# Loading the expert input tiles by transposing DMA: slot layout, semaphores and issue schedule of `xe`

A Trainium2 kernel in raw Bass, reviewed for correctness before it was run.

## The reference

~~~python
import numpy as np
import jax
import jax.numpy as jnp
def _softmax(x, axis=-1):
    return jax.nn.softmax(x, axis=axis)
def _gelu(x):
    return jax.nn.gelu(x, approximate=True)
def _silu(x):
    return jax.nn.silu(x)
def _sigmoid(x):
    return jax.nn.sigmoid(x)
def _layernorm(x, axis=-1, eps=1e-05):
    m = jnp.mean(x, axis=axis, keepdims=True)
    v = jnp.var(x, axis=axis, keepdims=True)
    return (x - m) / jnp.sqrt(v + eps)
def _scatter_add(tgt, idx, src, axis=0):
    return tgt.at[idx].add(src)
def _segment_sum(src, seg, n):
    return jax.ops.segment_sum(src, seg, n)
kernel_name = 'mk_cond_resid_d2_seqx_r4_e851e7'
def setup_inputs(seed: int=0):
    np.random.seed(seed)
    _w = jnp.asarray
    def _rec_inputs():
        import jax
        import jax.numpy as jnp
        _rk = jax.random.key(seed)
        x = -0.0002928 + 1 * jax.random.normal(jax.random.fold_in(_rk, 1), (32, 256, 256), jnp.float32)
        _lenS = 256 - jax.random.randint(jax.random.fold_in(_rk, 7), (32,), 0, max(1, 256 // 4) + 1, jnp.int32)
        _lenS2 = 256 - jax.random.randint(jax.random.fold_in(_rk, 8), (32,), 0, max(1, 256 // 4) + 1, jnp.int32)
        cond_1024 = 0.0061147 + 1.02565 * jax.random.normal(jax.random.fold_in(_rk, 11), (32, 256), jnp.float32)
        return (x, cond_1024)
    x, cond_1024 = _rec_inputs()
    def _L0_cond_setup():
        import jax, jax.numpy as jnp
        import numpy as np
        D, HS, HE, E, K = (256, 512, 256, 8, 2)
        B, T = (4, 256)
        N_SHARED = 1
        key = jax.random.key(seed)
        ks = jax.random.split(key, 9)
        g = lambda k, shape, s: jax.random.normal(k, shape, jnp.float32) * s
        return {'x': g(ks[0], (B, T, D), 1.0), 't_emb': g(ks[1], (B, D), 1.0), 'router_W': g(ks[2], (2 * D, E), 0.01), 'router_bias': jnp.zeros((E,), jnp.float32), 'w1': g(ks[3], (D, HS), 0.02), 'w3': g(ks[4], (D, HS), 0.02), 'w2': g(ks[5], (HS, D), 0.02), 'W1e': g(ks[6], (E, D, HE), 0.02), 'W2e': g(ks[7], (E, HE, D), 0.02)}
    _L0_cond_all = _L0_cond_setup()
    _L0_cond_in = {k: v for k, v in _L0_cond_all.items() if k in ('router_W', 'router_bias', 'w1', 'w3', 'w2', 'W1e', 'W2e')}
    del _L0_cond_all
    def _L1_cond_setup():
        import jax, jax.numpy as jnp
        import numpy as np
        LATENT = 256
        key = jax.random.key(seed)
        k1, k2, k3, k4 = jax.random.split(key, 4)
        B, T, D = (64, 128, LATENT)
        h_t = jax.random.normal(k1, (B, D), dtype=jnp.float32)
        z = jax.random.normal(k2, (B, T, D), dtype=jnp.float32)
        bound = 1.0 / np.sqrt(2 * D)
        W = jax.random.uniform(k3, (D, 2 * D), minval=-bound, maxval=bound, dtype=jnp.float32)
        b = jax.random.uniform(k4, (D,), minval=-bound, maxval=bound, dtype=jnp.float32)
        alpha = jnp.full((D,), 0.1, dtype=jnp.float32)
        return {'h_t': h_t, 'z': z, 'W': W, 'b': b, 'alpha': alpha}
    _L1_cond_all = _L1_cond_setup()
    _L1_cond_in = {k: v for k, v in _L1_cond_all.items() if k in ('W', 'b', 'alpha')}
    del _L1_cond_all
    return {'x': x, 'cond_1024': cond_1024, 'L0_cond_router_W': _L0_cond_in['router_W'], 'L0_cond_router_bias': _L0_cond_in['router_bias'], 'L0_cond_w1': _L0_cond_in['w1'], 'L0_cond_w3': _L0_cond_in['w3'], 'L0_cond_w2': _L0_cond_in['w2'], 'L0_cond_W1e': _L0_cond_in['W1e'], 'L0_cond_W2e': _L0_cond_in['W2e'], 'L1_cond_W': _L1_cond_in['W'], 'L1_cond_b': _L1_cond_in['b'], 'L1_cond_alpha': _L1_cond_in['alpha']}
def reference(x, cond_1024, L0_cond_router_W, L0_cond_router_bias, L0_cond_w1, L0_cond_w3, L0_cond_w2, L0_cond_W1e, L0_cond_W2e, L1_cond_W, L1_cond_b, L1_cond_alpha):
    import jax
    import jax.numpy as jnp
    def _L0_cond_ref(x, t_emb, router_W, router_bias, w1, w3, w2, W1e, W2e):
        import jax, jax.numpy as jnp
        import numpy as np
        D, HS, HE, E, K = (256, 512, 256, 8, 2)
        B, T = (4, 256)
        N_SHARED = 1
        Bb, Tt, C = x.shape
        xf = x.reshape(-1, C)
        tf = jnp.broadcast_to(t_emb[:, None, :], (Bb, Tt, C)).reshape(-1, C)
        N = xf.shape[0]
        shared = jax.nn.silu(xf @ w1) * (xf @ w3) @ w2
        s = jax.nn.sigmoid((jnp.concatenate([xf, tf], axis=-1) @ router_W).astype(jnp.float32))
        sel_scores = s + router_bias
        _, topk_idx = jax.lax.top_k(sel_scores, K)
        s_sel = jnp.take_along_axis(s, topk_idx, axis=1)
        denom = s_sel.sum(axis=1, keepdims=True)
        gates = jnp.where(denom > 1e-09, s_sel / (denom + 1e-09), 1.0 / K).astype(x.dtype)
        combine = jnp.zeros((N, E), x.dtype).at[jnp.arange(N)[:, None], topk_idx].add(gates)
        h = jax.nn.gelu(jnp.einsum('nc,ech->enh', xf, W1e), approximate=False)
        y = jnp.einsum('enh,ehc->enc', h, W2e)
        routed = jnp.einsum('ne,enc->nc', combine, y)
        return ((shared + routed) / (N_SHARED + K)).reshape(Bb, Tt, C)
    def _L1_cond_ref(h_t, z, W, b, alpha):
        import jax, jax.numpy as jnp
        import numpy as np
        LATENT = 256
        D = h_t.shape[-1]
        Wh = W[:, :D]
        Wz = W[:, D:]
        leak = 1.0 - alpha
        def step(h, z_t):
            gate = jax.nn.sigmoid(h @ Wh.T + z_t @ Wz.T + b)
            h_new = jnp.tanh(h * leak + gate * z_t)
            return (h_new, h_new)
        _, hs = jax.lax.scan(step, h_t, jnp.swapaxes(z, 0, 1))
        return jnp.swapaxes(hs, 0, 1)
    x = x + _L0_cond_ref(x, cond_1024, L0_cond_router_W, L0_cond_router_bias, L0_cond_w1, L0_cond_w3, L0_cond_w2, L0_cond_W1e, L0_cond_W2e)
    x = x + _L1_cond_ref(cond_1024, x, L1_cond_W, L1_cond_b, L1_cond_alpha)
    return x
_drawn_inputs = setup_inputs
def setup_inputs(seed=0):
    import zlib
    import numpy as np
    out = dict(_drawn_inputs(seed))
    spreads = {'L0_cond_router_bias': (0.0, 0.548), 'L1_cond_alpha': (0.10000000149011612, 0.6)}
    factors = {'L0_cond_router_W': 7.679,
     'L0_cond_w1': 7.038,
     'L0_cond_w3': 6.938,
     'L0_cond_w2': 6.949,
     'L0_cond_W1e': 4.391,
     'L0_cond_W2e': 4.18,
     'L1_cond_b': 47.419}
    for name, (base, spread) in spreads.items():
        noise = np.random.default_rng([zlib.crc32(name.encode()), seed]).standard_normal(out[name].shape)
        drawn = base * np.exp(spread * noise) if base else spread * noise
        out[name] = jnp.asarray(drawn.astype(out[name].dtype))
    for name, factor in factors.items():
        out[name] = (out[name] * factor).astype(out[name].dtype)
    return out
~~~

## The kernel before

This version passed the check below.

Parts that the change does not touch are left out, as marked.

~~~python
from contextlib import ExitStack
from itertools import count
import concourse.bass as bass
from concourse import mybir
F32 = mybir.dt.float32
F16 = mybir.dt.float16
I32 = mybir.dt.int32
ALU = mybir.AluOpType
ACT = mybir.ActivationFunctionType
AX_X = mybir.AxisListType.X
P = 128
TOPK = 2
N_SHARED = 1
EXPERT, SHARED, DRAIN = "expert", "shared", "drain"
SECTIONS = (12, 12, 12, 12, 12, 4)
GROUP = 4
N_DRAIN = 18
DOWN_LAG = 2
class Unit:
    def __init__(self, i, kind, n, k, nth, run):
        self.i, self.kind, self.n, self.k, self.nth, self.run = i, kind, n, k, nth, run
NS = len(SECTIONS)
PAIRS = [_j + 4 for _j in SECTIONS]
TILE0 = [sum(SECTIONS[:_n]) for _n in range(NS + 1)]
PAIR0 = [sum(PAIRS[:_n]) for _n in range(NS + 1)]
ORDER = ((SHARED, 0, 0, 12), (SHARED, 1, 0, 4), (EXPERT, 0, 0, 16), (SHARED, 1, 4, 12), (EXPERT, 1, 0, 16),
         (SHARED, 2, 0, 8), (EXPERT, 2, 0, 16), (SHARED, 2, 8, 12), (EXPERT, 3, 0, 16), (SHARED, 3, 0, 12),
         (EXPERT, 4, 0, 16), (SHARED, 4, 0, 12), (EXPERT, 5, 0, 8), (SHARED, 5, 0, 4))
UNITS = []
FIRST_PAIR = []
FIRST_SHARED = []
# ... lines 32 to 39 left out
N_UNITS = len(UNITS)
PAIR_UNIT = [_u.i for _u in UNITS if _u.kind == EXPERT]
UNITS += [Unit(N_UNITS + _k, DRAIN, NS, _k, _k, _k) for _k in range(N_DRAIN)]
def section_of(tile):
    return max(n for n in range(NS) if TILE0[n] <= tile)
def follows(n):
    return n > 0 and FIRST_PAIR[n] == FIRST_PAIR[n - 1] + PAIRS[n - 1]
N_GROUPS = TILE0[NS] // GROUP
AHEAD = [True] * N_GROUPS
FINISH = [FIRST_SHARED[_q] + GROUP for _q in range(N_GROUPS)]
for _q, _u in enumerate((37, 40, 43, 61, 64, 67, 83, 86, 89, 104, 107, 111, 132, 135, 138, 151)):
    FINISH[_q] = _u
AT_ONCE = (15,)
SUM_AT = {_q: [FINISH[_q] + 2 - (_q in AT_ONCE), FINISH[_q] + 3 - (_q in AT_ONCE)] for _q in range(N_GROUPS) if AHEAD[_q]}
PREP_UNIT = dict(zip(range(N_GROUPS), (-1, -1, 1, 3, 16, 17, 20, 30, 31, 40, 52, 53, 76, 78, 85, 106)))
LOGITS_UNIT = [2, 9, 34, 56, 90, 111]
RANKS_AFTER = [2, 3, 3, 4, 4, 4]
NEXT_LEAD = 5
ZERO_AT = 9
SCATTER_AT = [[_f + _j * _a // _b for _j in range(_n)] for _n, _f, _a, _b in zip(
    SECTIONS, (7, 18, 39, 63, 96, 118), (1, 1, 1, 1, 2, 1), (2, 1, 1, 1, 3, 1))]
GATHER_AT = [[_f + _j * _a // _b for _j in range(_n)] for _n, _f, _a, _b in zip(
    SECTIONS, (34, 58, 80, 100, 128, 148), (1, 1, 1, 1, 1, 1), (2, 2, 2, 2, 2, 2))]
STEP, HIGH, FILL = "step", "high", "fill"
GATE, STATE = "gate", "state"
MIX, REST = "mix", "rest"
Z = "z"
SCATTER_STEP = {
# ... lines 68 to 72 left out
GATHER_STEP = {
# ... lines 74 to 77 left out
OUT_AT = {
# ... lines 79 to 82 left out
PE_AT = {
# ... lines 84 to 208 left out
ACT_AT = {
# ... lines 210 to 329 left out
DVE_AT = {
# ... lines 331 to 444 left out
OUT, LOGITS, RANKS, SUM = "out", "logits", "ranks", "sum"
MISC = {_u + 1: (OUT, _c) for _u, _c in OUT_AT.items()}
for _u, _item in ([(LOGITS_UNIT[_n], (LOGITS, _n)) for _n in range(NS)]
                  + [(LOGITS_UNIT[_n] + RANKS_AFTER[_n], (RANKS, _n)) for _n in range(NS)]
                  + [(_u, (SUM, (_q, _kc))) for _q in SUM_AT for _kc, _u in enumerate(SUM_AT[_q])]):
    assert _u not in MISC, (_u, _item)
    MISC[_u] = _item
SPARE = [MISC[_u] for _u in sorted(MISC)]
TAKEN = 3.0e38
PAD = -3.0e38
FAR = 8192.0
N_ROUTER_CONST = 8
N_CONST = 18
N_ROUTE_LINKS = 11
MASK_LINK = 5
N_PLACE_LINKS = 11
SLOT_LINK = 10
OWNER_LINK = 9
def moe_gated_recurrence(nc, x, cond, router_w, router_b, w1, w3, w2, w1e, w2e, gate_w, gate_b, alpha, out):
    NB, T, C = x.shape
    E, _, HE = w1e.shape
    HS = w1.shape[1]
    KC = C // P
    TT = P // NB
    NJ = max(SECTIONS)
    TG = GROUP * TT
    G = TG * NB
    HALF = TG // 2
    COLS = KC * NB
    MID = HS // P
    NPAIR = max(PAIRS)
    NT = 2 * NPAIR
    NSTEP = T
    TS = 3 * HALF
    assert KC == 2 and HE == 2 * P and MID == 4 and E == 8 and TILE0[NS] * TT == T and GROUP == MID
    assert all(j % GROUP == 0 and (j * P * TOPK + E * (P - 1)) // P <= 2 * (j + 4) - 1 for j in SECTIONS)
    WUP = 64.0
    UP = 0.5 * WUP
    WDN = 64.0
    KEEP = 128.0
    HALVED = 0.5 / KEEP
    WSH = KEEP / (N_SHARED + TOPK)
    SHARE = 1.0 / ((N_SHARED + TOPK) * WDN)
    x_slots = [nc.dram_tensor(f"x_slots_{n}", [NT * P, 2 * C], F16).ap() for n in ("even", "odd")]
    y_slots = [nc.dram_tensor(f"y_slots_{n}", [NT * P, C], F32).ap() for n in ("even", "odd")]
    x_in = x.rearrange("b (q t j) c -> q b t (j c)", t=TT, j=GROUP)
    out_v = out.rearrange("b (a t j) c -> a b t (j c)", t=TT, j=2)
    with ExitStack() as ctx:
        def sb(name, shape, dt=F32):
            return ctx.enter_context(nc.sbuf_tensor(name, shape, dt))
        def sem(name):
            return ctx.enter_context(nc.semaphore(name))
        bank = [ctx.enter_context(nc.psum_tensor(f"bank{i}", [P, 512], F32)) for i in range(8)]
# ... lines 498 to 503 left out
        HL = ("high", "low")
        w1e_s = [[[sb(f"w1e_{h}_{k}{m}", [P, E, P], F16) for m in range(HE // P)] for k in range(KC)] for h in HL]
        w2e_s = [[sb(f"w2e_{h}_{k}", [P, E, C], F16) for k in range(HE // P)] for h in HL]
        w13_s = [sb(f"w13_{h}", [P, 2, KC, HS], F16) for h in HL]
        w2_s = [sb(f"w2_{h}", [P, MID, C], F16) for h in HL]
        gwt = [sb(f"gwt_{h}", [P, 2 * KC, C], F16) for h in HL]
        rw = sb("rw", [P, 2 * KC, E])
        rwx = [sb(f"rwx_{h}", [P, KC, E], F16) for h in HL]
        gb = sb("gb", [P, C], F16)
        al = sb("al", [P, KC])
        leak = sb("leak", [P, KC])
        leak_all = sb("leak_all", [P, KC, NB])
        ident = sb("ident", [P, P])
        ident_keep = sb("ident_keep", [P, P])
        below = sb("below", [P, P], F16)
        ones16 = sb("ones16", [P, P], F16)
        cond_t = sb("cond_t", [P, KC, NB, TT])
        cond_lg = sb("cond_lg", [P, E])
        rbias = sb("rbias", [P, E])
        zeros = sb("zeros", [P, 4 * C], F16)
        zero2 = sb("zero2", [P, 2])
        NXT = 2
        x_tok = sb("x_tok", [P, NXT, GROUP, C])
        NXP = 4
        x_parts = sb("x_parts", [P, NXP, GROUP, 2, C], F16)
        NXS = max(a + b for a, b in zip(SECTIONS, SECTIONS[1:])) // GROUP
        xs = sb("xs", [P, NXS, GROUP, 2, KC, P], F16)
        def by_tile(bank):
            return bank[:].rearrange("p (j s) -> p j s", j=GROUP)
# ... lines 533 to 536 left out
        def halves_free(eng, q):
            if q >= NXP:
                scattered(eng, section_of((q - NXP) * GROUP))
                turned(eng, q - NXP)
        lg = sb("lg", [P, NJ, E])
# ... lines 542 to 548 left out
        mask = sb("mask", [P, NJ, E])
        mask16 = sb("mask16", [P, NJ, E], F16)
        smask = sb("smask", [P, NJ, E])
        den = sb("den", [P, NJ])
# ... lines 553 to 556 left out
        alt = sb("alt", [P, NJ])
        part_a = sb("part_a", [P, NJ, E])
        part_b = sb("part_b", [P, NJ, E])
        comb = sb("comb", [P, NJ, E])
        full_at = sb("full_at", [P, NJ])
        tile_no = sb("tile_no", [P, NT])
        ranks = sb("ranks", [P, NJ * E + E])
        scan = [sb(f"scan{i}", [P, 2 * E]) for i in range(3)]
        tile_end = sb("tile_end", [P, E])
        tile_base = sb("tile_base", [P, E])
        past = sb("past", [P, NT, E])
        opened = past[:].rearrange("p n e -> p (n e)")[:, 0:E * NJ].rearrange("p (e k) -> p e k", e=E)
        owner_f = sb("owner_f", [P, NT])
        owner_c = sb("owner_c", [P, NT])
        owner = sb("owner", [P, 2, NPAIR], I32)
        slot = sb("slot", [P, NJ, E])
        slot_up = sb("slot_up", [P, NJ, E])
        slot_dn = sb("slot_dn", [P, NJ, E])
        top_slot = sb("top_slot", [P, NJ])
        low_slot = sb("low_slot", [P, NJ])
        is_top, is_low, gate_top, gate_low = part_a, part_b, slot, smask
        where = sb("where", [P, 3, NJ, TOPK], I32)
        gate2 = sb("gate2", [P, 3, NJ, TOPK])
        NIN = 4
        xe = sb("xe", [P, NIN, 2, KC, 2 * P], F16)
        full32 = sb("full32", [P, 2, 512])
        NR = 4
        hid = [sb(f"hid_{h}", [P, NR, 512], F16) for h in HL]
        NYS = 3
        y_pair = sb("y_pair", [P, NYS, 2 * C])
        NYG = 2 * GROUP
        y_got = sb("y_got", [P, NYG, TOPK, C])
        x_res = sb("x_res", [P, GROUP, C])
        r_part = sb("r_part", [P, 2, C])
        r_sum = sb("r_sum", [P, GROUP, C])
        gb_in, gb_full, cond_in = r_sum[0:2, 0], r_sum[0:2, 1], r_sum[0:NB, 2]
        NZQ = 6
        zq = sb("zq", [P, NZQ, TG, KC, NB])
        kept = sb("kept", [P, 2, KC, NB])
        taken = sb("taken", [P, 2, KC, NB])
        NZS = 3
        zs = [sb(f"zs_{h}", [P, NZS, HALF, KC, NB], F16) for h in HL]
        hist = sb("hist", [P, TS, KC, NB])
        hs = [sb(f"hs_{h}", [P, 2, KC, NB], F16) for h in HL]
        th = sb("th", [P, 2, KC, NB])
        pre = sb("pre", [P, 2, KC, NB])
        o_ch = sb("o_ch", [P, KC, 2, NB, TT])
        o_tok = sb("o_tok", [P, 2, 2, C])
        NSTAGE = 4
        gb_hi, gb_lo, gb_lo2 = (zs[0][0:2, i].rearrange("p t k b -> p (t k b)")[:, 0:C] for i in range(3))
        NW = 4 * C
        stage = y_got[:].rearrange("p j i c -> p (j i c)").rearrange("p (n w) -> p n w", n=NSTAGE)
        gw = hist[:].rearrange("p t k b -> p (t k b)")[:, 0:KC * 2 * C].rearrange("p (k c) -> p k c", k=KC)
        s_x = [sem(f"s_x{i}") for i in range(NXT)]
        s_xs = [sem(f"s_xs{i}") for i in range(NXP)]
        s_res = sem("s_res")
        s_rw = sem("s_rw")
        s_rbias = sem("s_rbias")
        s_small = sem("s_small")
        s_cond = sem("s_cond")
        s_gw = sem("s_gw")
        s_stage = [sem(f"s_stage{i}") for i in range(NSTAGE)]
        s_ident = sem("s_ident")
        s_zero0 = sem("s_zero0")
        s_zero = [sem(f"s_cleared{i}") for i in range(4)]
        s_const = sem("s_const")
        s_convhi = sem("s_convhi")
        s_conv = sem("s_conv")
        s_turn0 = sem("s_turn0")
        s_gwhi = sem("s_gwhi")
        s_gwlo = sem("s_gwlo")
        s_condt = sem("s_condt")
        s_clg_ps = sem("s_clg_ps")
        s_xin = [sem(f"s_xin{i}") for i in range(NIN)]
        s_up = sem("s_up")
        s_su = sem("s_su")
        s_prod = sem("s_prod")
        s_hi = sem("s_hi")
        s_lo = sem("s_lo")
        s_down = sem("s_down")
        s_ev = sem("s_ev")
        s_yw = [sem(f"s_yw{i}") for i in range(NYS)]
        s_got = [sem(f"s_got{i}") for i in range(NYG)]
        s_rp = sem("s_rp")
        s_r = sem("s_r")
        s_half = sem("s_half")
        s_y = sem("s_y")
        s_part = sem("s_part")
        s_z = sem("s_z")
        s_zhi = sem("s_zhi")
        s_zlo = sem("s_zlo")
        s_step = sem("s_step")
        s_th = sem("s_th")
        s_mixed = sem("s_mixed")
        s_pre = sem("s_pre")
        s_h = sem("s_h")
        s_hhi = sem("s_hhi")
        s_hlo = sem("s_hlo")
# ... lines 655 to 676 left out
        def tiles_of(u):
            return 1 if u.k == PAIRS[u.n] - 1 else 2
        def hidden(u):
            return 2 * P * tiles_of(u) if u.kind == EXPERT else MID * P
        def released(eng, what, part):
            at = SPARE.index((what, part))
# ... lines 683 to 685 left out
            if what == OUT:
                eng.wait_ge(s_otok, part + 1)
            elif what == LOGITS:
                eng.wait_ge(s_lg, part + 1)
            elif what == SUM:
                eng.wait_ge(s_z, part[0] * KC + part[1] + 1)
            else:
# ... lines 693 to 702 left out
        def turn_banks(q):
            return y_ps if q == 1 else gate_ps
        def scattered(eng, n):
            eng.wait_ge(s_scat[n % 2], sum(SECTIONS[n % 2:n + 1:2]) * (16 * TOPK))
        def up_bank(u):
# ... lines 708 to 712 left out
        def pairs_before(u):
            return sum(1 for i in PAIR_UNIT if i < u.i)
        def after_shared(eng, u, at):
            last = UNITS[u.i - u.run - 1]
            use = max(v for v in range(2 * last.run + 2) if v % 3 == at)
            eng.wait_ge((s_su, s_prod)[use % 2], last.nth - last.run + use // 2 + 1)
        def up_free(eng, u):
            if u.run >= 2:
# ... lines 721 to 723 left out
        def shared_free(eng, u, i):
# ... lines 725 to 727 left out
            if use < 2:
                eng.wait_ge(s_hi, first - 1 + use)
            elif use == 2:
                eng.wait_ge(s_ev, pairs_before(u) - 1)
            else:
                eng.wait_ge((s_su, s_prod)[(use - 3) % 2], u.nth - u.run + (use - 3) // 2 + 1)
        def summed(eng, q):
            if AHEAD[q]:
# ... lines 736 to 738 left out
        def down_free(eng, u):
            if u.run >= 2:
                eng.wait_ge(s_ev, u.nth - 1)
            elif u.run == 0:
                after_shared(eng, u, 2)
            else:
                summed(eng, UNITS[u.i - u.run - 1].nth // MID)
        CONV = [("w13", 0), ("w13", 1), ("w2", 0)]
        N_SHARED_CONV = len(CONV)
        N_ACT_LOADS = 2
        CONV += [("w1e", i) for i in range(4)] + [("w2e", i) for i in range(4)]
        CONV_SLOT = [-1, -1, 0, 2, 4, 6, 8, 9, 10, 11, 13]
        TURN_UNIT = {2: 1, 3: 3, 4: 5, 5: 7}
        N_TURN = TILE0[2] // GROUP
        CONSTANTS_AT, SETUP_AT = FIRST_PAIR[0] + 2, FIRST_PAIR[0] + 3
# ... lines 754 to 790 left out
        def _(sp):
            def load_x(q):
                if q >= NXT:
                    tokens_free(sp, q - NXT)
                sp.dma_start(x_tok[:, q % NXT].rearrange("p j c -> p (j c)"), x_in[q]).then_inc(s_x[q % NXT], 16)
            def load_res(q):
                if q > 0:
                    sp.wait_ge(s_r, q * GROUP)
                sp.dma_start(x_res[:].rearrange("p j c -> p (j c)"), x_in[q]).then_inc(s_res, 16)
            def turn_x(q, tiles=(0, 1, 2, 3)):
                if q >= NXS:
                    sp.wait_ge(s_up, FIRST_SHARED[q - NXS] + MID)
                for i in range(2):
                    if 2 * i in tiles:
                        sp.wait_ge(s_xlo, 2 * q + i + 1)
                        sp.dma_start_transpose(xs[:, q % NXS, 2 * i:2 * i + 2].rearrange("p j h k s -> p (j h k) s"),
                                               halves(q)[:, 2 * i:2 * i + 2].rearrange("p j h c -> p (j h c)")
                                               ).then_inc(s_xs[q % NXP], 16)
            def load_weight(n):
                src, _, a, k, w = conv_parts(CONV[n])
                if n >= NSTAGE:
                    sp.wait_ge(s_conv, n - NSTAGE + 1)
                dst = stage[:, n % NSTAGE, 0:a * k * w]
                if a == 1:
                    sp.dma_start(dst.rearrange("p (k w) -> p k w", k=k), src).then_inc(s_stage[n % NSTAGE], 16)
                else:
                    sp.dma_start(dst.rearrange("p (a k w) -> p a k w", a=a, k=k), src
                                 ).then_inc(s_stage[n % NSTAGE], 16)
            def load_pair(n, p):
                nth = PAIR0[n] + p
                if nth >= NIN:
                    sp.wait_ge(s_up, PAIR_UNIT[nth - NIN] + 1)
                rows = P if p == PAIRS[n] - 1 else 2 * P
                sp.dma_start_transpose(xe[:, nth % NIN].rearrange("p h k s -> p (h k) s")[:, :, 0:rows],
                                       x_slots[n % 2][2 * p * P:2 * p * P + rows, :]).then_inc(s_xin[nth % NIN], 16)
            def first_pairs(n):
                scattered(sp, n)
                for p in range(NIN):
                    load_pair(n, p)
            def store(c):
                sp.wait_ge(s_otok, c + 1)
                sp.dma_start(out_v[c], o_tok[:, c % 2].rearrange("p j c -> p (j c)")).then_inc(s_out[c % 4], 16)
            def store_pair(u):
                if u.k == 0 and u.n >= 2:
                    sp.wait_ge(s_r, TILE0[u.n - 1])
                sp.wait_ge(s_ev, u.nth + 1)
                n_rows = tiles_of(u) * P
                sp.dma_start(y_slots[u.n % 2][2 * u.k * P:2 * u.k * P + n_rows, :].rearrange("(i p) c -> p i c", p=P),
                             y_pair[:, u.nth % NYS, 0:tiles_of(u) * C].rearrange("p (i c) -> p i c", c=C)
                             ).then_inc(s_yw[u.nth % NYS], 16)
            def prepare(at):
                for q in range(NXT, N_GROUPS):
                    for i in range(2):
                        if PREP_UNIT[q] + i == at:
                            if q >= N_TURN:
                                turn_x(q, (2 * i, 2 * i + 1))
                            if i == 1 and q + NXT < N_GROUPS:
                                load_x(q + NXT)
            def body(u):
                for q in range(N_GROUPS):
                    if u.i == FINISH[q] - 2:
                        load_res(q)
                if u.kind == EXPERT and u.k + NIN < PAIRS[u.n]:
                    load_pair(u.n, u.k + NIN)
                elif u.kind == EXPERT and u.n + 1 < NS and follows(u.n + 1):
                    if u.k + NIN == PAIRS[u.n]:
                        scattered(sp, u.n + 1)
                    load_pair(u.n + 1, u.k + NIN - PAIRS[u.n])
                done = units_at(u.i - DOWN_LAG, EXPERT)
                if done and (u.kind == EXPERT or u.run == 0):
                    store_pair(done)
                    if u.kind == SHARED:
                        store_pair(units_at(u.i - 1, EXPERT))
                prepare(u.i)
                for n in range(NSTAGE + N_SHARED_CONV, len(CONV)):
                    if CONV_SLOT[n - NSTAGE] + 1 == u.i:
                        load_weight(n)
                if MISC.get(u.i, (None,))[0] == OUT:
                    store(MISC[u.i][1])
                for n in range(NS):
                    if u.i + NEXT_LEAD == FIRST_PAIR[n] and not follows(n):
                        first_pairs(n)
            for q in range(NXT):
                load_x(q)
            sp.wait_ge(s_x[1], 16)
            for n in range(N_ACT_LOADS, NSTAGE):
                load_weight(n)
            for k in range(KC):
                sp.dma_start(al[:, k:k + 1], alpha.rearrange("(k p a) -> k p a", p=P, a=1)[k]).then_inc(s_small, 16)
            sp.dma_start(gb_in[:], gate_b.rearrange("(a c) -> a c", a=1).broadcast_to([2, C])).then_inc(s_small, 16)
            sp.dma_start(gw, gate_w.rearrange("(k p) c -> p k c", p=P)).then_inc(s_gw, 16)
            for n in range(NSTAGE, NSTAGE + N_SHARED_CONV):
                load_weight(n)
            for u in UNITS:
                body(u)
            for part in range(4):
                sp.wait_ge(s_out[part], 16 * (NSTEP // HALF // 4))
        @block.gpsimd
        def _(pool):
# ... lines 890 to 906 left out
            def clear_slots(at, par, first, last):
                cleared[at] = first < last
                if first < last:
                    pool.dma_start(x_slots[par][2 * first * P:2 * last * P, :].rearrange("(a p i) c -> p a (i c)", p=P, i=2),
                                   zeros[:].rearrange("p (a c) -> p a c", a=1).broadcast_to([P, last - first, 4 * C])
                                   ).then_inc(s_zero[at], 16)
            pool.wait_ge(s_conv, N_ACT_LOADS)
            pool.wait_ge(s_zero0, 2)
            clear_slots(0, 0, 0, PAIRS[0])
            passed = [0]
            def pass_fence():
# ... lines 918 to 923 left out
            def third(first, i):
                if i % 3 == 0:
                    pool.wait_ge(s_down, first + i // 3 - DOWN_LAG)
                elif i % 3 == 2:
                    pool.wait_ge(s_up, first + i // 3 + 1)
            def half(first, i):
                if i % 2 == 0:
                    pool.wait_ge(s_down, first + i // 2 - DOWN_LAG)
                else:
                    pool.wait_ge(s_up, first + i // 2 + 1)
            def after_step(steps, n, j, k):
                if n in steps and steps[n][j * TOPK + k] >= 0:
                    pool.wait_ge(s_step, steps[n][j * TOPK + k] + 1)
            def scatter(n, j):
                if j == 0:
# ... lines 939 to 942 left out
                    if n >= 2:
                        pool.wait_ge(s_up, FIRST_PAIR[n - 2] + PAIRS[n - 2])
                    pass_fence()
                q, i = divmod(TILE0[n] + j, GROUP)
                for k in range(TOPK):
                    if n == 0:
                        third(SCATTER_AT[0][0], j * TOPK + k)
                    elif n == 1:
                        half(SCATTER_AT[1][0], j * TOPK + k)
                    after_step(SCATTER_STEP, n, j, k)
                    pool.indirect_dma_start(x_slots[n % 2], at_slots(n, j, k),
                                            halves(q)[:, i].rearrange("p h c -> p (h c)"), None).then_inc(s_scat[n % 2], 16)
            def gather(n, j):
# ... lines 956 to 964 left out
                for k in range(TOPK):
                    if n < 2:
                        third(GATHER_AT[n][0], j * TOPK + k)
                    after_step(GATHER_STEP, n, j, k)
                    pool.indirect_dma_start(y_got[:, tile % NYG, k, :], None, y_slots[n % 2][0:(2 * PAIRS[n] - 1) * P, :],
                                            at_slots(n, j, k)).then_inc(s_got[tile % NYG], 16)
            def body(u):
                paced = False
                for n in range(NS):
                    for at, steps, transfer in ((SCATTER_AT, SCATTER_STEP, scatter), (GATHER_AT, GATHER_STEP, gather)):
                        for j in range(SECTIONS[n]):
                            if at[n][j] == u.i:
                                if not paced and n > 1 and n not in steps:
                                    pool.wait_ge(s_up, min(u.i, N_UNITS))
                                    paced = True
                                transfer(n, j)
                if u.i == ZERO_AT:
                    clear_slots(1, 1, 0, PAIRS[1])
                if u.i == max(SCATTER_AT[1]):
                    clear_slots(2, 0, PAIRS[0], NPAIR)
                    clear_slots(3, 1, PAIRS[1], NPAIR)
            for u in UNITS:
                body(u)
        @block.scalar
        def _(act):
# ... lines 990 to 1007 left out
            def act_sigmoid(n):
                J = SECTIONS[n]
# ... lines 1010 to 1012 left out
                nc.scalar.activation(sg[:, 0:J], lg[:, 0:J], ACT.Sigmoid).then_inc(s_sg, 1)
                nc.scalar.preload_act_table(ACT.Gelu if UNITS[LOGITS_UNIT[n] + 2].kind == EXPERT else ACT.Silu)
            def act_out(c):
                act.wait_ge(s_turno, c + 1)
# ... lines 1017 to 1020 left out
            def gelu_full(u):
                act.wait_ge(s_up, u.i + 1)
                nc.scalar.activation(full32[:, u.i % 2, 0:hidden(u)], up_bank(u)[:, 0:hidden(u)], ACT.Gelu, scale=1.0 / UP)
            def gelu_high(u):
                nc.scalar.activation(hid[0][:, u.i % NR, 0:hidden(u)], up_bank(u)[:, 0:hidden(u)], ACT.Gelu, scale=1.0 / UP
                                     ).then_inc(s_hi, 1)
            def result(u):
                act.wait_ge(s_down, u.i + 1)
                if u.nth >= NYS:
                    act.wait_ge(s_yw[u.nth % NYS], u.nth // NYS * 16)
                some = slice(0, tiles_of(u) * C)
                nc.scalar.activation(y_pair[:, u.nth % NYS, some], down_bank(u)[:, some], ACT.Copy).then_inc(s_ev, 1)
            def silu(u):
                act.wait_ge(s_up, u.i + 1)
                if u.i >= 2:
                    act.wait_ge(s_lo, u.i - 1)
                nc.scalar.activation(full32[:, u.i % 2], shared_bank(u, 0)[:], ACT.Silu, scale=1.0 / UP).then_inc(s_su, 1)
            def shared_high(u):
                act.wait_ge(s_prod, u.nth + 1)
                nc.scalar.activation(hid[0][:, u.i % NR], full32[:, u.i % 2], ACT.Copy).then_inc(s_hi, 1)
            def act_residual(q, gap):
# ... lines 1042 to 1074 left out
            def body(u):
                place = count()
                def gap():
                    for what, s in ACT_AT.get((u.i, next(place)), ()):
                        if what == GATE:
                            act_gate(s)
                        elif what == STATE:
                            act_h(s)
                        else:
# ... lines 1084 to 1091 left out
                for q in range(N_GROUPS):
                    if u.i == (FIRST_SHARED[q] + MID + DOWN_LAG if AHEAD[q] else max(FIRST_SHARED[q] + MID, FINISH[q]) + 2):
                        act_residual(q, gap)
                        gap()
                if u.kind == EXPERT:
                    gelu_full(u)
                gap()
# ... lines 1099 to 1158 left out
        def _(dve):
# ... lines 1160 to 1174 left out
            def logits(n):
                J = SECTIONS[n]
# ... lines 1177 to 1259 left out
            N_PLACE = N_PLACE_LINKS + 1
            def place(n, first, last, gap):
                J = SECTIONS[n]
# ... lines 1263 to 1270 left out
            def product(u):
                buf = full32[:, u.i % 2]
                dve.wait_ge(s_su, u.nth + 1)
                dve.scalar_tensor_tensor(buf, buf, 1.0 / UP, shared_bank(u, 1)[:], ALU.mult, ALU.mult
                                         ).then_inc(s_prod, 1)
# ... lines 1276 to 1359 left out
            def body(u):
                at = count()
                def gap():
                    for what, s in DVE_AT.get((u.i, next(at)), ()):
                        if what == MIX:
                            rec_pre(s)
                        elif what == REST:
                            rec_low(s)
                        else:
# ... lines 1369 to 1376 left out
                gap()
                if u.kind == EXPERT:
                    low(u)
                elif before and u.kind == SHARED:
                    low(before)
                gap()
# ... lines 1383 to 1402 left out
                gap()
                for n in range(NS):
                    since = u.i - LOGITS_UNIT[n]
                    if since == 0:
# ... lines 1407 to 1476 left out
        def _(pe):
            PASSES = ((0, 0), (1, 0), (0, 1))
            def mm(out_ap, w, mov, start, stop):
                return pe.matmul(out_ap, w, mov, start=start, stop=stop, skip_group_check=True)
            def pairs(out_ap, w, mov, start, stop, chunks):
                last, n = None, len(chunks) * 3
                for i, k in enumerate(chunks):
                    for j, (a, c) in enumerate(((0, 0), (1, 0), (0, 1))):
                        last = mm(out_ap, w(a, k), mov(c, k), start and i == 0 and j == 0, stop and i * 3 + j == n - 1)
                return last
            experts, owners = {}, {}
            MOST = 12
            def load_experts(n, first, last):
                pe.wait_ge(s_chain, n * N_PLACE_LINKS + OWNER_LINK)
                _, pairs_of = nc.values_load_multi_w_load_instructions(
                    owner[0:1, n % 2, first:last], engines=(mybir.EngineType.PE,), min_val=0, max_val=E * E - 1,
                    skip_runtime_bounds_check_because="both owners are clamped to 0..E-1 where they are made")
                for p in range(first, last):
                    owners[n, p] = pairs_of[p - first]
            def part_experts(n, p):
                both = owners.pop((n, p))
                experts[p % 4, 0], experts[p % 4, 1] = both % E, both // E
            def up_part(u, i, h, k, n):
                a, c = ((0, 0), (0, 1), (1, 0))[n]
                return mm(up_bank(u)[:, (h * tiles_of(u) + i) * P:(h * tiles_of(u) + i + 1) * P], w1e_s[a][k][h][:, experts[u.k % 4, i], :],
                          xe[:, u.nth % NIN, c, k, i * P:(i + 1) * P], k == 0 and n == 0, k == 1 and n == 2)
            def down_part(u, i, h, n):
                a, c = ((0, 0), (1, 0), (0, 1))[n]
                return mm(down_bank(u)[:, i * C:(i + 1) * C], hid[a][:, u.i % NR, (h * tiles_of(u) + i) * P:(h * tiles_of(u) + i + 1) * P],
                          w2e_s[c][h][:, experts[u.k % 4, i], :], h == 0 and n == 0, h == 1 and n == 2)
            def expert_unit(up, down, gap):
                if up:
                    if up.nth == 0:
                        pe.wait_ge(s_conv, len(CONV))
                    if not down:
                        up_free(pe, up)
                    pe.wait_ge(s_xin[up.nth % NIN], (up.nth // NIN + 1) * 16)
                if down:
                    down_free(pe, down)
                    pe.wait_ge(s_lo, down.i + 1)
                for i in range(2):
                    to_up, to_down = up and i < tiles_of(up), down and i < tiles_of(down)
                    for h in range(2):
                        for n in range(3):
                            for m in (2 * n, 2 * n + 1) if to_up else ():
                                last_up = up_part(up, i, h, m // 3, m % 3)
                            if to_down:
                                last_down = down_part(down, i, h, n)
                            if n < 2 and (to_up or to_down):
                                gap()
                        if to_up and i == tiles_of(up) - 1 and h == 1:
                            last_up.then_inc(s_up, 1)
                        if to_down and i == tiles_of(down) - 1 and h == 1:
                            last_down.then_inc(s_down, 1)
                        if i == 0 and h == 1 and up and up.k + 2 == MOST < PAIRS[up.n]:
                            load_experts(up.n, MOST, PAIRS[up.n])
                        if i == 0 and h == 1 and up and up.k + 2 == PAIRS[up.n] and up.n + 1 < NS and follows(up.n + 1):
                            load_experts(up.n + 1, 0, min(MOST, PAIRS[up.n + 1]))
                        if i == 1 and h == 0 and up and up.k + 1 < PAIRS[up.n]:
                            part_experts(up.n, up.k + 1)
                        gap()
            def up_shared(u, gap):
                q, m = divmod(u.nth, MID)
                if m == 0:
                    turned(pe, q)
                for i in range(2):
                    if u.nth == 0:
                        pe.wait_ge(s_conv, i + 1)
                    shared_free(pe, u, i)
                    if i == 1 and u.run == 0 and u.i > 0:
                        expert_unit(None, units_at(u.i - 1, EXPERT), gap)
                    ahead = units_at(u.i + 2, EXPERT)
                    if ahead and ahead.run == 0 and i == 1:
                        load_experts(ahead.n, 0, min(MOST, PAIRS[ahead.n]))
                    for k in range(KC):
                        for n, (a, c) in enumerate(PASSES):
# ... lines 1553 to 1556 left out
                        if i == 1 and k == KC - 1:
                            last.then_inc(s_up, 1)
                        gap()
            def down_shared(u, gap):
                q, m = divmod(u.nth, MID)
                if u.run == 0 and u.i > 0:
                    pe.wait_ge(s_ev, pairs_before(u))
                if m == 0 and q > 0:
                    summed(pe, q - 1)
                if u.nth == 0:
                    pe.wait_ge(s_conv, N_SHARED_CONV)
                    turned(pe, 1)
# ... lines 1569 to 1621 left out
            def misc(what, part, gap):
# ... lines 1623 to 1632 left out
                elif what == RANKS:
                    J = SECTIONS[part]
# ... lines 1635 to 1641 left out
                    last.then_inc(s_rkps, 1)
                elif what == SUM:
                    sum_routed(*part, gap)
                else:
# ... lines 1646 to 1652 left out
            def body(u):
                place = count()
                def gap():
                    for what, s in PE_AT.get((u.i, next(place)), ()):
                        if what == FILL:
                            gate_fill(s)
                        elif what == HIGH:
                            gate_high(s)
                        else:
                            gate_step(s)
                for q in TURN_UNIT:
                    if u.i == TURN_UNIT[q]:
                        turn_tokens(q)
                pair_down, shared_down = units_at(u.i - DOWN_LAG, EXPERT), units_at(u.i - DOWN_LAG, SHARED)
                if shared_down and u.kind != SHARED:
                    down_shared(shared_down, gap)
                gap()
                if u.kind == EXPERT:
                    if u.k == 0:
                        part_experts(u.n, 0)
                    expert_unit(u, pair_down, gap)
                elif u.kind == SHARED:
                    if u.run == 0 and pair_down:
                        expert_unit(None, pair_down, gap)
# ... lines 1677 to 1726 left out
_INS = ['x', 'cond_1024', 'L0_cond_router_W', 'L0_cond_router_bias', 'L0_cond_w1', 'L0_cond_w3', 'L0_cond_w2',
        'L0_cond_W1e', 'L0_cond_W2e', 'L1_cond_W', 'L1_cond_b', 'L1_cond_alpha']
_OUTS = [((32, 256, 256), 'float32')]
def kernel(**inputs):
# ... lines 1731 to 1736 left out
    for name in _INS:
        a = _np.ascontiguousarray(inputs[name])
        arrays[f"in_{name}_dram"] = a
        args.append(nc.dram_tensor(f"in_{name}_dram", a.shape, _mybir.dt.from_np(a.dtype), kind="ExternalInput").ap())
    for i, (shape, dtype) in enumerate(_OUTS):
        dt = _mybir.dt.from_np(_np.dtype(dtype))
        args.append(nc.dram_tensor(f"out_{i}_dram", shape, dt, kind="ExternalOutput").ap())
# ... lines 1744 to 1748 left out
~~~

## The change

The change halves the number of transposing DMAs that bring scattered token rows from `x_slots` into SBUF for the expert matmuls. One DMA now fetches two pairs (up to four 128-row tiles), so `xe` becomes two slots of double width in the same space, with one semaphore per slot. The SP queue issues the later loads of a section at its odd pairs, once both pairs that used the slot have finished their up matmuls. The PE picks its tile inside the wider slot by the parity of the pair number.

~~~diff
--- before.py
+++ after.py
@@ -577,9 +577,9 @@
         is_top, is_low, gate_top, gate_low = part_a, part_b, slot, smask
         where = sb("where", [P, 3, NJ, TOPK], I32)
         gate2 = sb("gate2", [P, 3, NJ, TOPK])
         NIN = 4
-        xe = sb("xe", [P, NIN, 2, KC, 2 * P], F16)
+        xe = sb("xe", [P, NIN // 2, 2, KC, 4 * P], F16)
         full32 = sb("full32", [P, 2, 512])
         NR = 4
         hid = [sb(f"hid_{h}", [P, NR, 512], F16) for h in HL]
         NYS = 3
@@ -626,9 +626,9 @@
         s_gwhi = sem("s_gwhi")
         s_gwlo = sem("s_gwlo")
         s_condt = sem("s_condt")
         s_clg_ps = sem("s_clg_ps")
-        s_xin = [sem(f"s_xin{i}") for i in range(NIN)]
+        s_xin = [sem(f"s_xin{i}") for i in range(NIN // 2)]
         s_up = sem("s_up")
         s_su = sem("s_su")
         s_prod = sem("s_prod")
         s_hi = sem("s_hi")
@@ -815,19 +815,19 @@
                     sp.dma_start(dst.rearrange("p (k w) -> p k w", k=k), src).then_inc(s_stage[n % NSTAGE], 16)
                 else:
                     sp.dma_start(dst.rearrange("p (a k w) -> p a k w", a=a, k=k), src
                                  ).then_inc(s_stage[n % NSTAGE], 16)
-            def load_pair(n, p):
+            def load_pairs(n, p):
                 nth = PAIR0[n] + p
                 if nth >= NIN:
-                    sp.wait_ge(s_up, PAIR_UNIT[nth - NIN] + 1)
-                rows = P if p == PAIRS[n] - 1 else 2 * P
-                sp.dma_start_transpose(xe[:, nth % NIN].rearrange("p h k s -> p (h k) s")[:, :, 0:rows],
-                                       x_slots[n % 2][2 * p * P:2 * p * P + rows, :]).then_inc(s_xin[nth % NIN], 16)
+                    sp.wait_ge(s_up, PAIR_UNIT[nth - NIN + 1] + 1)
+                rows = 3 * P if p == PAIRS[n] - 2 else 4 * P
+                sp.dma_start_transpose(xe[:, nth // 2 % 2].rearrange("p h k s -> p (h k) s")[:, :, 0:rows],
+                                       x_slots[n % 2][2 * p * P:2 * p * P + rows, :]).then_inc(s_xin[nth // 2 % 2], 16)
             def first_pairs(n):
                 scattered(sp, n)
-                for p in range(NIN):
-                    load_pair(n, p)
+                for p in range(0, NIN, 2):
+                    load_pairs(n, p)
             def store(c):
                 sp.wait_ge(s_otok, c + 1)
                 sp.dma_start(out_v[c], o_tok[:, c % 2].rearrange("p j c -> p (j c)")).then_inc(s_out[c % 4], 16)
             def store_pair(u):
@@ -849,14 +849,15 @@
             def body(u):
                 for q in range(N_GROUPS):
                     if u.i == FINISH[q] - 2:
                         load_res(q)
-                if u.kind == EXPERT and u.k + NIN < PAIRS[u.n]:
-                    load_pair(u.n, u.k + NIN)
-                elif u.kind == EXPERT and u.n + 1 < NS and follows(u.n + 1):
-                    if u.k + NIN == PAIRS[u.n]:
-                        scattered(sp, u.n + 1)
-                    load_pair(u.n + 1, u.k + NIN - PAIRS[u.n])
+                if u.kind == EXPERT and u.k % 2 == 1:
+                    if u.k - 1 + NIN < PAIRS[u.n]:
+                        load_pairs(u.n, u.k - 1 + NIN)
+                    elif u.n + 1 < NS and follows(u.n + 1):
+                        if u.k - 1 + NIN == PAIRS[u.n]:
+                            scattered(sp, u.n + 1)
+                        load_pairs(u.n + 1, u.k - 1 + NIN - PAIRS[u.n])
                 done = units_at(u.i - DOWN_LAG, EXPERT)
                 if done and (u.kind == EXPERT or u.run == 0):
                     store_pair(done)
                     if u.kind == SHARED:
@@ -1498,9 +1499,10 @@
                 experts[p % 4, 0], experts[p % 4, 1] = both % E, both // E
             def up_part(u, i, h, k, n):
                 a, c = ((0, 0), (0, 1), (1, 0))[n]
                 return mm(up_bank(u)[:, (h * tiles_of(u) + i) * P:(h * tiles_of(u) + i + 1) * P], w1e_s[a][k][h][:, experts[u.k % 4, i], :],
-                          xe[:, u.nth % NIN, c, k, i * P:(i + 1) * P], k == 0 and n == 0, k == 1 and n == 2)
+                          xe[:, u.nth // 2 % 2, c, k, (u.nth % 2 * 2 + i) * P:(u.nth % 2 * 2 + i + 1) * P],
+                          k == 0 and n == 0, k == 1 and n == 2)
             def down_part(u, i, h, n):
                 a, c = ((0, 0), (1, 0), (0, 1))[n]
                 return mm(down_bank(u)[:, i * C:(i + 1) * C], hid[a][:, u.i % NR, (h * tiles_of(u) + i) * P:(h * tiles_of(u) + i + 1) * P],
                           w2e_s[c][h][:, experts[u.k % 4, i], :], h == 0 and n == 0, h == 1 and n == 2)
@@ -1509,9 +1511,9 @@
                     if up.nth == 0:
                         pe.wait_ge(s_conv, len(CONV))
                     if not down:
                         up_free(pe, up)
-                    pe.wait_ge(s_xin[up.nth % NIN], (up.nth // NIN + 1) * 16)
+                    pe.wait_ge(s_xin[up.nth // 2 % 2], (up.nth // NIN + 1) * 16)
                 if down:
                     down_free(pe, down)
                     pe.wait_ge(s_lo, down.i + 1)
                 for i in range(2):
~~~

## The check

The check is the build for the chip, then a run in the instruction-level simulator with its race detector on. The run must end, and the outputs must be finite and agree with the reference within bounds. The ways it can end:

A. it passes
B. a data race: two accesses to the same memory (SBUF, PSUM or DRAM) that nothing orders, a PSUM bank conflict among them
C. a semaphore race: a wait that different increments can meet, or an increment or clear that is not ordered with a wait and can change what the wait sees
D. deadlock or hang: instructions wait on each other for ever, whether the build finds the cycle, the simulator stops, or the run times out
E. NaN or inf turns up in an output or on the way
F. wrong values: finite, but they differ from the reference by more than the check allows
G. a read of memory that was never written or still holds another tile's data, or an access out of bounds
H. the build refuses the kernel: no space, an operand or instruction that the hardware rules do not allow, or a check of the builder such as low-precision accumulation
I. the chip stops the program with an error

## The review, before the run

**Overwriting `xe` while the PE still reads it.** This is the highest risk, because one DMA now covers two pairs.
- `load_pairs` waits `s_up >= PAIR_UNIT[nth - NIN + 1] + 1`. A load at even `nth` overwrites pairs `nth-4` and `nth-3`, and the wait names `nth-3`, the later of them.
- For `nth=4` the wait is on pair 1. For `nth=16` (section 1, `p=0`) it is on pair 13, and for `nth=18` on pair 15.
- `s_up` is incremented on the last up matmul of each unit, in unit order, so both readers are done.

**Slot parity across sections.** `PAIRS` is 16,16,16,16,16,8, so `PAIR0` is 0,16,32,48,64,80. Every `PAIR0` is a multiple of 4, so `nth // 2 % 2` alternates without a break and `nth % 2` equals `k % 2`.

**Counts on `s_xin`.** Slot 0 takes loads `nth=0,4,8,...` and slot 1 takes `nth=2,6,10,...`, each adding 16. The PE waits for `(nth // NIN + 1) * 16`: pairs 0–3 wait for 16 on their slot, pairs 4–7 for 32. The next load on a slot is issued only after the PE has passed the previous wait, so two increments are never in flight on one semaphore.

**Coverage of loads.** `first_pairs` issues `p=0,2`. Odd `k` issues `p=k+3`: 4,6,...,14 for 16 pairs, and 4,6 for 8. At `k=13` and `k=15`, `u.k - 1 + NIN < PAIRS` is false. From `ORDER` the expert runs start at units 16, 40, 64, 84, 112 and 140, with shared units between them. `follows` is therefore never true and the second branch is dead. No pair is loaded twice or missed.

**Tail and indices.** The last load has `p == PAIRS[n] - 2` and takes `3 * P` rows. For `p=14` that is tiles 28–30 of 32. The single-tile last pair reads columns `2P:3P`, which were written; columns `3P:4P` are stale but never read. A full load puts tiles 2p..2p+3 in columns `0:4P`, matching `(u.nth % 2 * 2 + i) * P`.

**DRAM reuse.** A scatter of section n waits for `FIRST_PAIR[n - 2] + PAIRS[n - 2]` on `s_up`. That implies every load of section n-2 has landed, since the PE waited on each. The rows read are the same as before and are cleared or scattered first.

**Deadlock.** This is the place that deserves the least trust.
- The load for pair `k+3` now sits in SP's body of unit k, one unit later than before. Nothing SP waits on earlier may need that later PE unit.
- The load's own wait is for `u.i + 1`, the same kind of wait as before.
- `load_res` in unit 41 waits for group 1 on `s_r`. The PE itself sums that group at units 42 and 43, before unit 44 needs the new load. Units 65, 84 and 87 work out the same way (sums at 66, 85 and 88; loads needed at 68, 88 and 90).
- In an expert unit `store_pair` waits for a result two units back and, for the first pair of sections 2 and up, also for `s_r` at `TILE0[u.n - 1]`, the tiles of sections up to `u.n - 2`. `prepare` waits on scatters long finished. `store` needs the output turn of its own unit.
- At unit 79, `first_pairs(3)` waits for `s_up` 78 and then 80; the old four loads also ended on 80.

**Orderings lost on SP.** At even `k`, SP no longer waits on `s_up`. The other SP transfers carry their own waits, among them `s_ev`, `s_r`, `s_otok`, `s_xlo`, and the explicit `s_up` in `turn_x`.

**Build rules.** `xe` keeps 8 KiB per partition. The transpose is fp16 from 384 or 512 rows, multiples of 16, into SBUF on the SP queue. This meets the constraints in the Trainium skill ("DMA: Bandwidth & Descriptors"). All transposes still issue from one stream. The old form already had more than 128 rows and a partial width, so only an unseen size limit could refuse it.

**Numerics.** The operands, pass order and start/stop flags of each matmul are unchanged. PSUM use is unchanged.

A 89%, B 3%, C 1%, D 3%, E 0.5%, F 1%, G 0.5%, H 1.5%, I 0.5%.

Forecast: A

## The result

The version passed the check. It also gave the right result on a Trainium2 chip.

## Which parts matter

Each of these was run through the same check:

- the change without its part at lines 630 to 630 (from `s_xin = [sem(f"s_xin{i}") for i in range(NIN)]`) of the kernel before: passed the check
- the change without its part at lines 1513 to 1513 (from `pe.wait_ge(s_xin[up.nth % NIN], (up.nth // NIN + 1) * 16)`) of the kernel before: was refused by the build ("IndexError: list index out of range /   line 1477, in moe_gated_recurrence: @block.tensor /   line 1728, in _: body(u)")

## Why

**Overwriting a slot of `xe`.** One DMA now refills a slot that two pairs read. The line `sp.wait_ge(s_up, PAIR_UNIT[nth - NIN + 1] + 1)` names the later reader: the load of pairs 4 and 5 waits for pair 1 (unit 17), so for `s_up` at 18. `s_up` rises on a unit's last up matmul, in unit order, so pair 0 has been read as well.

The old index, `nth - NIN`, would have waited only for pair 0. The DMA could then have rewritten columns `2 * P` to `4 * P` while pair 1 still read them, which is a data race (not run).

**Which slot and which columns.** `PAIRS` is 16, 16, 16, 16, 16, 8, so every `PAIR0[n]` is a multiple of 4. SP computes the slot as `nth // 2 % 2` from an even `nth`. The PE computes the same value for both pairs of a load, and `u.nth % 2 * 2 + i` picks the tile inside the slot. Leaving that index as `i` would have fed the even pair's rows to the odd pair: finite but wrong values (not run).

**Counts on `s_xin`.** There are 88 pairs, hence 44 loads, 22 on each semaphore. Pairs 0 to 3 wait for 16 on their slot's semaphore, pairs 4 to 7 for 32, by `(up.nth // NIN + 1) * 16`. The next load on a slot follows the up matmuls of both its readers, so the PE has already passed both waits on the earlier value. Two loads on one semaphore are never in flight together.

**What the partial runs settle.** With the semaphore list left at four, the change still passed: only entries 0 and 1 are indexed, so that part only drops two unused semaphores. With the PE's wait left as `up.nth % NIN`, the build stopped with an IndexError, since pair 2 asks for entry 2 of a list of two.

These runs concern indexing only. Leaving both parts old would build that wait, but `s_xin[2]` would never be raised and the PE would stay at pair 2 (not run).

**The tail.** `rows = 3 * P if p == PAIRS[n] - 2 else 4 * P` loads three tiles at the end of a section. The last pair has one tile and reads columns `2 * P` to `3 * P`, which that load wrote. Reading four tiles there would still have stayed inside `x_slots`, whose rows are `NT * P`, with `NT` at 32.

**The SP queue.** SP issues in order, and the load for an even pair, from pair 4 of a section on, now sits one unit later. In unit 41, `load_res` comes before the load of pair 4 of section 1; formerly that load was issued in unit 40. `load_res` waits for group 1 on `s_r`.

The PE sums group 1 at units 42 and 43 and needs the new load only at unit 44. Units 65, 84 and 87 are the other `load_res` units inside expert runs. The groups they wait for are summed at 66–67, 85–86 and 88–89, while the next loads are needed at 68, 88 and 90.

The code that raises `s_r` is left out. That nothing waits forever is therefore settled by the passing run, not by the printed lines alone.

**Not settled.** No time was shown for either version. The load for an even pair, from pair 4 of a section on, now has one unit less lead before the PE needs it, so the runs do not say whether fewer, larger DMAs gain anything.

## On a chip

The chip run shown gave the right result, so correctness there rests on that run; it is one result and gives neither a time nor every possible interleaving of DMA and PE. The Trainium skill ("DMA: Bandwidth & Descriptors") says that transposes in flight from two streams can corrupt each other silently; in the lines shown every DMA transpose is issued from SP.

## The review in hindsight

The forecast was right. The deciding step was the overwrite: the review saw that one DMA now covers two readers, checked that the wait names "`nth-3`, the later of them", and counted `nth=4`, 16 and 18. The parity argument over `PAIR0` and the `s_xin` counts closed the other risks of the new layout.

It also named the right place to distrust. The in-order SP queue really did change, and the review found all four expert units that hold a `load_res`.

One sentence there is weaker than it sounds: "`prepare` waits on scatters long finished". The waits visible in `turn_x` are on `s_xlo` and, for `q >= NXS`, on `s_up`, and `tokens_free` is left out. The `load_res` argument likewise infers from the PE's sums when `s_r` is raised, because the code that raises it is left out. Neither gap changed the outcome.

## What to carry to other kernels

When several transfers are merged into one, check that the waits before the overwrite cover every reader of everything the merged transfer overwrites; here one wait on the later reader did, because both readers finish in order on one engine. Then recompute slot, semaphore index and wait value together, for producer and consumer, over every section boundary. When a transfer moves later in an in-order queue, list the waits that now stand in front of it and check that none needs work that depends on that transfer. A part whose removal still passes may be mere housekeeping, and a build error in a partial run tells nothing of the synchronisation.
